# A change to a kernel

A Trainium2 kernel in raw Bass for eight cores. Each change is traced through the code before it is run; then its result is given, and at the end why.

## The inputs

From the reference program:

~~~python
kernel_name = 'mk_cond_seq_d1_seqx_r2_1c7d14'
~~~

The reference program's inputs, by name, type and shape, before any split over the cores:

~~~text
x: float32 [4, 1024, 512]
cond_1024: float32 [4, 512]
L0_cond_Wm: float32 [512, 3072]
L0_cond_bm: float32 [3072]
L0_cond_Lam_re: float32 [128]
L0_cond_Lam_im: float32 [128]
L0_cond_B_re: float32 [128, 512]
L0_cond_B_im: float32 [128, 512]
L0_cond_C_re: float32 [512, 128]
L0_cond_C_im: float32 [512, 128]
L0_cond_D_diag: float32 [512]
L0_cond_log_step: float32 [128]
L0_cond_Wc: float32 [512, 1024]
L0_cond_bc: float32 [1024]
L0_cond_W1: float32 [512, 2048]
L0_cond_b1: float32 [2048]
L0_cond_W2: float32 [2048, 512]
L0_cond_b2: float32 [512]
~~~

## The kernel

This version passes the check below. Parts that the changes do not touch are left out, as marked.

~~~python
from contextlib import ExitStack
import numpy as np
import concourse.bass as bass
from concourse import mybir
F32 = mybir.dt.float32
F32R = mybir.dt.float32r
I32 = mybir.dt.int32
ALU = mybir.AluOpType
ACT = mybir.ActivationFunctionType
P = 128
BATCH, LEN, D = 4, 1024, 512
CORES = 8
PER_SEQ = CORES // BATCH
TOK = LEN // PER_SEQ
TILES = TOK // P
HALVES = 2
HTOK = TOK // HALVES
HTILES = TILES // HALVES
STATES = 128
KD = D // P
HID = 4 * D
# ... lines 22 to 28 stand in the diff
EPS = 1e-5
# ... lines 30 to 39 stand in the diff
SM_D = SM_B1 + FT
# ... lines 41 to 48 stand in the diff
ON_GPSIMD = range(TILES - 2, TILES)
ROUND = 1.5 * 2.0 ** 23
ROUND12 = 1.5 * 2.0 ** 11
def f32_parts(value, bits):
    parts = []
    for b in bits:
        m, e = np.frexp(value)
        part = float(np.ldexp(np.round(np.ldexp(m, b)), int(e) - b))
# ... lines 57 to 62 left out
SIN_TERMS = [(-1.0) ** k * np.pi ** (2 * k + 1) / float(np.prod(np.arange(1, 2 * k + 2))) for k in range(7)]
TWICE_COS_TERMS = [2 * (-1.0) ** k * np.pi ** (2 * k) / float(np.prod(np.arange(1, 2 * k + 1))) for k in range(8)]
# ... lines 65 to 67 left out
SMALLS = SM_CONST + len(CONSTS)
def build(nc, x_in, prefix_in, cond_in, cond_row_in, small_in, mod_in, rows_in, b_in, c_in, w1_in, w2_in, out):
    with ExitStack() as ctx:
        def sb(name, shape, dt=F32, stack=ctx):
            return stack.enter_context(nc.sbuf_tensor(name, shape, dt))
        def sem(name):
            return ctx.enter_context(nc.semaphore(name))
        def overlaid(*tensors):
            with ExitStack() as stack:
                return [sb(*t, stack=stack) for t in tensors]
# ... lines 78 to 84 stand in the diff
            if g == 1:
                prefix, = overlaid(("prefix", [P, TILES, D]))
            if g == 2:
# ... lines 88 to 91 left out
        mod_w, = overlaid(("mod_w", [P, MODS, KD * D]))
# ... lines 93 to 96 left out
        b_raw = sb("b_raw", [P, KD, 2, STATES])
        c_nat, = overlaid(("c_nat", [P, KD, 2, STATES]))
        u2 = sb("u2", [P, KD, HTOK])
        c_gated = sb("c_gated", [P, 2, D])
        x = sb("x", [P, TILES, D])
        y = sb("y", [P, TILES, D])
        u_hi = sb("u_hi", [P, KD, TOK], F32R)
# ... lines 104 to 112 stand in the diff
        cond_row = sb("cond_row", [P, D])
        small = sb("small", [P, SMALLS])
        cond = sb("cond", [P, KD, STRIP])
        ff_rows = sb("ff_rows", [P, D])
        ones = sb("ones", [P, P])
        mcol = sb("mcol", [P, MODS * KD])
        par = sb("par", [P, MODS * KD])
        dcol = sb("dcol", [P, 2 * KD])
# ... lines 121 to 125 left out
        state = sb("state", [P, 16])
        col = sb("col", [P, 24])
        col_i = sb("col_i", [P, 2], I32)
        grid = sb("grid", [P, 6, RAMP])
        grid_i = sb("grid_i", [P, RAMP], I32)
        act_scratch = sb("act_scratch", [P, 1])
        bank = [ctx.enter_context(nc.psum_tensor(f"bank{m}", [P, TOK], F32)) for m in range(8)]
        small_loaded, cond_loaded, cond_row_loaded, b2_loaded = (
# ... lines 134 to 142 stand in the diff
        y_out = [sem(f"y_out{n}") for n in range(len(PIECES))]
        y_stored = [sem(f"y_stored{n}") for n in range(len(PIECES))]
# ... lines 145 to 160 stand in the diff
            sem(n) for n in ("a1_ready", "s1_ready", "skip_ready", "ff_par_ready"))
        c_scaled, c_turned, c_ready, v_ready = (sem(n) for n in ("c_scaled", "c_turned", "c_ready", "v_ready"))
# ... lines 163 to 169 stand in the diff
        w1_hi_done, w1_split, w2_hi_done, w2_split = (
            sem(n) for n in ("w1_hi_done", "w1_split", "w2_hi_done", "w2_split"))
        hid_done, gelu_done, h_hi_done, h_lo_done, h_used = (
            sem(n) for n in ("hid_done", "gelu_done", "h_hi_done", "h_lo_done", "h_used"))
        ff_col_ready, ff_diag_ready, ff_row_done, ff_row_ready = (
            sem(n) for n in ("ff_col_ready", "ff_diag_ready", "ff_row_done", "ff_row_ready"))
        y_biased, acc_done, gated = sem("y_biased"), sem("acc_done"), sem("gated")
        def tile(i):
            return slice(i * P, (i + 1) * P)
        def half(h):
            return slice(h * HTOK, (h + 1) * HTOK)
        def param(c, k):
            return par[:, c * KD + k:c * KD + k + 1]
        def params(c):
            return par[:, c * KD:(c + 1) * KD]
        def mods(c):
            return mcol[:, c * KD:(c + 1) * KD]
        def const(i):
            return small[:, SM_CONST + i:SM_CONST + i + 1]
        def c(i):
            return col[:, i:i + 1]
        def coarse(i):
            return grid[:, i, 0:COARSE].unsqueeze(2).to_broadcast([P, COARSE, FINE])
        def fine(i):
            return grid[:, i, COARSE:RAMP].unsqueeze(1).to_broadcast([P, COARSE, FINE])
        def as_grid(o):
            return o.rearrange("p (a b) -> p a b", b=FINE)
# ... lines 197 to 204 stand in the diff
            return bank[k]
        def own_b(h, part):
            return bank[OWN_B[h][part]][:, 0:HTOK]
        def pre_bank(k):
# ... lines 209 to 220 stand in the diff
            return slice(first * P, end * P)
        def hidden(step):
            return bank[step % LAG][:, tokens(step)]
# ... lines 224 to 238 stand in the diff
                part = slice(g * GROUP, (g + 1) * GROUP)
                sp.dma_start(w2_raw[:, part], w2_in[:, part]).then_inc(w2_loaded[g], 16)
# ... lines 241 to 268 stand in the diff
            sp.wait_ge(rotated_in, HALVES)
            load_w1(3)
            sp.wait_ge(ff_rows_done, 1)
            load_w2(3)
            sp.dma_start(row_b2[:], rows_in).then_inc(b2_loaded, 16)
            for n, (i, cols) in enumerate(PIECES):
                sp.wait_ge(y_out[n], 1)
                sp.dma_start(out[i, :, cols], x[:, i, cols]).then_inc(y_stored[n], 16)
            for n in range(len(PIECES)):
                sp.wait_ge(y_stored[n], 16)
        @block.gpsimd
        def _(pool):
            steps = [0]
            def side(ins):
                steps[0] += 1
                ins.then_inc(pool_step, 1)
            def then(ins):
                side(ins)
                pool.wait_ge(pool_step, steps[0])
            def ts(o, a, s1, s2=None, op0=ALU.mult, op1=ALU.add):
                then(nc.gpsimd.tensor_scalar(o, a, s1, s2, op0, ALU.bypass if s2 is None else op1))
            def tt(o, a, b, op):
                then(nc.gpsimd.tensor_tensor(o, a, b, op))
            def mul(o, a, b):
                return nc.gpsimd.tensor_tensor(o, a, b, ALU.mult)
            def add(o, a, b):
                return nc.gpsimd.tensor_tensor(o, a, b, ALU.add)
# ... lines 296 to 302 stand in the diff
            then(nc.gpsimd.tensor_copy(n, grid_i[:]))
            pool.wait_ge(small_loaded, 16)
            pool.wait_ge(dt_ready, 1)
            angle, turn = c(4), float(np.float32(1 / (2 * np.pi)))
# ... lines 307 to 314 left out
            turns, whole = grid[:, 1], grid[:, 2]
            side(nc.gpsimd.tensor_scalar(whole, n, c(5), ROUND, ALU.mult, ALU.add))
            ts(turns, n, c(5))
            ts(whole, whole, ROUND, None, ALU.subtract)
# ... lines 319 to 347 stand in the diff
                sub(w1_lo[g][:, :, part], w1_raw[g][:, :, part], w1_hi[g][:, :, part].bitcast(F32))\
                    .then_inc(w1_split, count)
            def ff_input_lo(h):
# ... lines 351 to 360 stand in the diff
                    ff_input_lo(1)
            pool.wait_ge(ff_row_ready, 1)
# ... lines 363 to 374 left out
        def _(pe):
            def product(dst, w_hi, w_lo, v_hi, v_lo, first, last):
                nc.tensor.matmul(dst, w_hi, v_hi, start=first, stop=False)
# ... lines 378 to 385 stand in the diff
                for k in range(KD):
                    pe.wait_ge(pre_u_ready, k + 1)
                    last = nc.tensor.matmul(bank[PRE_B[c]][:], b_raw[:, k, c], pre_u[:, k],
                                            start=(k == 0), stop=(k == KD - 1))
                last.then_inc(pre_b_done, 1)
            def own_b_product(h, c):
                for k in range(KD):
                    pe.wait_ge(u1_ready, k + 1)
# ... lines 394 to 407 stand in the diff
                for k in range(KD):
                    for j, c in enumerate(FF_MODS):
                        strip = slice(j * STRIP, (j + 1) * STRIP)
# ... lines 411 to 418 left out
            def wide_row(dst, done):
                for k in range(KD):
# ... lines 421 to 450 stand in the diff
                    last = nc.tensor.transpose(bank[C_BANK + part][:, tile(k)], c_nat[:, k, part], unit)
            last.then_inc(c_turned, 1)
            own_b_product(1, 1)
            def skip_product(i):
                pe.wait_ge(v_ready, i // HTILES + 1)
                pe.wait_ge(prefix_summed, 1)
                if i == C_BANK - TILES:
                    pe.wait_ge(c_ready, 2)
                for k in range(KD):
                    nc.tensor.matmul(tile_bank(i)[:, tile(k)], v[:, k, tile(i)], unit, is_transpose=True,
                                     start=(k == 0), stop=False)
            def c_product(i):
                if i == 0:
# ... lines 464 to 475 stand in the diff
            def turn_y(i):
                pe.wait_ge(y_normed, i + 1)
# ... lines 478 to 498 stand in the diff
                g, part = f // GROUP, tile(f % GROUP)
                if step >= LAG:
# ... lines 501 to 503 left out
                for j, k in enumerate((*DVE_CHUNKS, *ACT_CHUNKS)):
                    if step in (0, ALONE):
                        made, of = (u2_lo_done, DVE_CHUNKS) if k in DVE_CHUNKS else (u2_other_lo_done, ACT_CHUNKS)
                        pe.wait_ge(made, (end // HTILES - 1) * len(of) + of.index(k) + 1)
# ... lines 508 to 526 left out
                    last.then_inc(h_used, 1)
            for step in range(STEPS):
# ... lines 529 to 535 stand in the diff
                        turn_y(i)
                if step == FF_GATE_AT:
                    pe.wait_ge(ones_set, 1)
# ... lines 539 to 543 left out
        def _(act):
            steps = [0]
            def then(ins):
                steps[0] += 1
                ins.then_inc(act_step, 1)
                act.wait_ge(act_step, steps[0])
            def copy(o, a):
                return nc.scalar.activation(o, a, ACT.Copy)
            def scaled(o, a, s):
                return nc.scalar.activation(o, a, ACT.Copy, scale=s)
            def affine(o, a, s, b):
                return nc.scalar.activation(o, a, ACT.Identity, scale=s, bias=b)
# ... lines 556 to 569 left out
            unit = small[:, SM_UNIT:SM_UNIT + P]
# ... lines 571 to 574 left out
            polynomial(c(22), RATE, 6, 0)
            exponential(RADIUS, c(21), c(22), col_i[:, 1:2]).then_inc(radius_ready, 1)
# ... lines 577 to 611 stand in the diff
                for k in range(KD):
                    last = scaled(v[:, k, half(h)], u1[:, k, half(h)], dcol[:, KD + k:KD + k + 1])
                last.then_inc(v_ready, 1)
            skip_input(0)
            act.wait_ge(c_turned, 1)
# ... lines 617 to 626 stand in the diff
                elif f % GROUP == 0:
                    act.wait_ge(ff_rows_done, 1)
                act.wait_ge(w2_loaded[f // GROUP], 16)
                copy(w2_hi[:, f], w2_raw[:, f]).then_inc(w2_hi_done, 1)
            def ff_input(h):
                act.wait_ge(ff_par_ready, 1)
                act.wait_ge(y_turned, (h + 1) * HTILES)
# ... lines 634 to 645 stand in the diff
                split_w1(f)
            for f in range(W2_AHEAD):
                split_w2(f)
            ff_input(0)
            for step in range(STEPS):
                act.wait_ge(hid_done, step + 1)
                f = SCHEDULE[step][2]
                nc.scalar.activation(hidden(step), hidden(step), ACT.Gelu_apprx_tanh,
                                     bias=small[:, SM_B1 + f:SM_B1 + f + 1]).then_inc(gelu_done, 1)
# ... lines 655 to 673 left out
        def _(dve):
            steps = [0]
            def side(ins):
                steps[0] += 1
                ins.then_inc(dve_step, 1)
            def settle():
                dve.wait_ge(dve_step, steps[0])
            def then(ins):
                side(ins)
                settle()
            def tt(o, a, b, op):
                return nc.vector.tensor_tensor(o, a, b, op)
            def add(o, a, b):
                return tt(o, a, b, ALU.add)
            def sub(o, a, b):
                return tt(o, a, b, ALU.subtract)
            def mul(o, a, b):
                return tt(o, a, b, ALU.mult)
            def stt(o, a, s, b, op0, op1, **k):
                return nc.vector.scalar_tensor_tensor(o, a, s, b, op0, op1, **k)
            def ts(o, a, s1, s2, op0, op1):
                return nc.vector.tensor_scalar(o, a, s1, s2, op0, op1)
# ... lines 696 to 724 left out
            def normalize(o, a, i, n):
                return ts(o[:, i], a[:, i], moments[:, n, 0:1], rstd[:, n:n + 1], ALU.subtract, ALU.mult)
# ... lines 727 to 736 left out
            def bias(c):
                return small[:, SM_BIAS + c * KD:SM_BIAS + (c + 1) * KD]
# ... lines 739 to 761 left out
            def first_stats(tiles, loaded, a):
                for i in tiles:
                    dve.wait_ge(loaded[i % TILES], 16)
                    side(nc.vector.bn_stats(stats[:, i], a[:, i % TILES]))
                settle()
                for i in tiles:
                    side(nc.vector.bn_aggr(moments[:, i], stats[:, i]))
                settle()
            def shifts(tiles):
                return stt(shift_ln[:, tiles], moments[:, tiles, 0], -1.0, rstd[:, tiles], ALU.mult, ALU.mult)
            pre = slice(TILES, 2 * TILES)
# ... lines 773 to 818 stand in the diff
            then(mul(c(16), c(11), im))
# ... lines 820 to 854 stand in the diff
                part = half(h)
                dve.wait_ge(rotated_in, h + 1)
                if h == 0:
                    dve.wait_ge(prefix_summed, 1)
                settle()
                for j in range(2):
                    scan = z[:, j, part]
                    last = nc.vector.tensor_tensor_scan(scan, RADIUS.to_broadcast([P, HTOK]), scan, st(8 + 2 * h + j),
                                                        ALU.mult, ALU.add)
                    if j == 0:
# ... lines 865 to 883 stand in the diff
                dve.wait_ge(c_done, i + 1)
                then(add(y[:, i], x[:, i], tile_bank(i)[:]))
# ... lines 886 to 891 left out
            def second_normalize(h):
                for i in range(h * HTILES, (h + 1) * HTILES):
                    normalize(x, y, i, 2 * TILES + i).then_inc(y_normed, 1)
# ... lines 895 to 901 stand in the diff
                for j, k in enumerate(DVE_CHUNKS):
                    dve.wait_ge(dve_step, steps[0] - len(DVE_CHUNKS) + 1 + j)
                    low(u_lo[:, k, half(h)], u2[:, k], u_hi[:, k, half(h)]).then_inc(u2_lo_done, 1)
# ... lines 905 to 936 left out
            for step in range(STEPS):
                dve.wait_ge(h_hi_done, step + 1)
# ... lines 939 to 944 stand in the diff
                    second_moments(1)
                    rsqrt(second(1), 0, 5)
# ... lines 947 to 988 left out
    small = [cols(bias_all[SOURCE[c]]) for c in range(MODS)]
# ... lines 990 to 992 left out
        b, part = divmod(core, PER_SEQ)
        second = np.full((P, 1), part, np.float32)
# ... lines 995 to 1011 left out
~~~

## The check

Each version is built for the chip and then run in the instruction-level simulator with its race detector on. The run must end, and the outputs must be finite and agree with the reference within bounds. A version can fail by a data race, a semaphore race, a deadlock, NaN or inf, wrong values, a read of memory that it has not written, or a refusal by the build. The simulator fills memory that was never written with NaN and refuses most reads of bytes that still belong to an earlier tile.

## Change 1, to the kernel above

~~~diff
--- before.py
+++ after.py
@@ -22,7 +22,7 @@
 FT = HID // P
 GROUP = 4
 GROUPS = FT // GROUP
-ALONE = 7
+ALONE = 10
 SCHEDULE = [(0, HTILES if f < ALONE else TILES, f) for f in range(FT)] + [(HTILES, TILES, f) for f in range(ALONE)]
 STEPS = len(SCHEDULE)
 LAG = 2
@@ -30,10 +30,10 @@
 A1, S1, GA, F1, A2, S2, SF, GF = range(8)
 SOURCE = {A1: 1, S1: 0, GA: 2, F1: 4, A2: 6, S2: 7, SF: 3, GF: 5}
 FF_MODS = (F1, A2, S2, SF)
-LN_MODS = (A1, S1)
-ON_TENSOR = (*LN_MODS, *FF_MODS)
+SPREAD = (A1, S1, GA)
+ON_TENSOR = (*SPREAD, *FF_MODS)
 MODS = 8
-SUMMED = {c: n + 1 for n, c in enumerate((GA, GF))}
+SUMMED = {c: n + 1 for n, c in enumerate((GF,))}
 STRIP = 32
 SM_BIAS = 0
 SM_B1 = SM_BIAS + MODS * KD
@@ -41,8 +41,8 @@
 SM_RE, SM_IM, SM_STEP, SM_SECOND = (SM_D + KD + i for i in range(4))
 SM_UNIT = SM_SECOND + 1
 SM_CONST = SM_UNIT + P
-FINE = 32
-COARSE = TOK // FINE
+FINE = 16
+COARSE = HTOK // FINE
 RAMP = COARSE + FINE
 PIECES = [(i, slice(0, D)) for i in range(TILES - 2)]
 PIECES += [(TILES - 2, slice(c, c + D // 2)) for c in (0, D // 2)] + [(TILES - 1, slice(0, D))]
@@ -78,7 +78,7 @@
         w1_raw, w1_lo, w1_hi = [], [], []
         for g in range(GROUPS):
             if g == GROUPS - 1:
-                cos, sin, pre_c, pre_s = overlaid(*((n, [P, TOK]) for n in ("cos", "sin", "pre_c", "pre_s")))
+                cos, sin, pre_c, pre_s = overlaid(*((n, [P, HTOK]) for n in ("cos", "sin", "pre_c", "pre_s")))
             w1_raw += overlaid((f"w1_raw{g}", [P, KD, TOK]))
             w1_lo.append(sb(f"w1_lo{g}", [P, KD, TOK], F32R))
         for g in range(GROUPS):
@@ -104,9 +104,10 @@
         u1, = overlaid(("u1", [P, KD, TOK]))
         u_lo = sb("u_lo", [P, KD, TOK], F32R)
         h_hi, h_lo = sb("h_hi", [P, LAG, TOK], F32R), sb("h_lo", [P, LAG, TOK], F32R)
-        out_c, out_s = sb("out_c", [P, TOK]), sb("out_s", [P, TOK])
-        part_c, part_s = sb("part_c", [P, TOK]), sb("part_s", [P, TOK])
-        decay = sb("decay", [P, TOK])
+        out_c, out_s = sb("out_c", [P, HTOK]), sb("out_s", [P, HTOK])
+        part_c, part_s = sb("part_c", [P, HTOK]), sb("part_s", [P, HTOK])
+        decay = sb("decay", [P, HTOK])
+        sums = sb("sums", [P, 4, HALVES])
         diag = sb("diag", [P, KD, P])
         row_b2 = sb("row_b2", [P, D])
         ff_row = sb("ff_row", [P, D])
@@ -134,9 +135,9 @@
             sem(n) for n in ("small_loaded", "cond_loaded", "cond_row_loaded", "b2_loaded"))
         prefix_loaded = [sem(f"prefix_loaded{i}") for i in range(TILES)]
         x_loaded = [sem(f"x_loaded{i}") for i in range(TILES)]
-        mod_loaded = {c: sem(f"mod_loaded{c}") for c in range(MODS) if c not in LN_MODS}
-        a1_loaded = [sem(f"a1_loaded{k}") for k in range(KD)]
-        s1_loaded = [sem(f"s1_loaded{k}") for k in range(KD)]
+        mod_loaded = [sem(f"mod_loaded{c}") for c in range(MODS)]
+        rows_done, rows_copied, cols_turned = (
+            [sem(f"{n}{c}") for c in SPREAD] for n in ("rows_done", "rows_copied", "cols_turned"))
         b_loaded, c_loaded = sem("b_loaded"), sem("c_loaded")
         w1_loaded = [sem(f"w1_loaded{g}") for g in range(GROUPS)]
         w2_loaded = [sem(f"w2_loaded{g}") for g in range(GROUPS)]
@@ -145,16 +146,15 @@
         pool_step, dve_step, act_step = sem("pool_step"), sem("dve_step"), sem("act_step")
         ones_set = sem("ones_set")
         dt_ready, rate_clipped, radius_ready = (sem(n) for n in ("dt_ready", "rate_clipped", "radius_ready"))
-        turns_ready, grid_ready, cos_ready, sin_ready = (
-            sem(n) for n in ("turns_ready", "grid_ready", "cos_ready", "sin_ready"))
-        decay_ready, prefix_table_ready = sem("decay_ready"), sem("prefix_table_ready")
+        turns_ready = sem("turns_ready")
+        prefix_table_ready = sem("prefix_table_ready")
         gain_ready, gain_scaled, out_table_ready = (
             sem(n) for n in ("gain_ready", "gain_scaled", "out_table_ready"))
         own_rstd_ready, pre_rstd_ready = sem("own_rstd_ready"), sem("pre_rstd_ready")
-        x_normed, x_late_normed, x_low_turned, x_high_turned, u1_ready = (
-            sem(n) for n in ("x_normed", "x_late_normed", "x_low_turned", "x_high_turned", "u1_ready"))
+        x_normed, x_late_normed, x_turned, u1_ready = (
+            sem(n) for n in ("x_normed", "x_late_normed", "x_turned", "u1_ready"))
         pre_normed, pre_turned, pre_u_ready = sem("pre_normed"), sem("pre_turned"), sem("pre_u_ready")
-        mod_dve, a1_done, s1_done = sem("mod_dve"), sem("a1_done"), sem("s1_done")
+        mod_dve = sem("mod_dve")
         ff_rows_done, ff_rows_copied, ff_cols_turned, cols_biased = (
             sem(n) for n in ("ff_rows_done", "ff_rows_copied", "ff_cols_turned", "cols_biased"))
         a1_ready, s1_ready, skip_ready, ff_par_ready = (
@@ -163,7 +163,6 @@
         b_done, rotated_in = sem("b_done"), sem("rotated_in")
         pre_b_done, prefix_summed = sem("pre_b_done"), sem("prefix_summed")
         scanned, states_ready, minus_im_ready = sem("scanned"), sem("states_ready"), sem("minus_im_ready")
-        late_states_ready, late_minus_im_ready = sem("late_states_ready"), sem("late_minus_im_ready")
         c_done = sem("c_done")
         y_normed, y_turned, u2_copied, u2_hi_done, u2_lo_done, u2_other_lo_done = (
             sem(n) for n in ("y_normed", "y_turned", "u2_copied", "u2_hi_done", "u2_lo_done", "u2_other_lo_done"))
@@ -197,8 +196,8 @@
         DT, RADIUS, RATE, STEP = c(0), c(1), c(2), c(3)
         GAIN_RE, GAIN_IM, INVERSE = c(17), c(18), c(10)
         OWN_B, PRE_B = ((0, 1), (2, 3)), (4, 5)
-        A1_BANK, S1_BANK, C_BANK = 3, 2, 6
-        LOW_CHUNKS, HIGH_CHUNKS = range(KD // 2), range(KD // 2, KD)
+        C_BANK = 6
+        ROW_BANK, COL_BANK = {A1: 0, S1: 2, GA: 6}, {A1: 1, S1: 3, GA: 7}
         X_ON_VECTOR = range(TILES // 2, TILES)
         FF_ROW_BANK, FF_COL_BANK = 0, 1
         def x_bank(k):
@@ -209,12 +208,12 @@
             return bank[KD + k]
         def tile_bank(i):
             return bank[TILES + i]
-        Y_BANK = 2
+        Y_BANK = (6, 2)
         def y_turn(i, k):
             at = (k % 2) * HTOK + (i % HTILES) * P
-            return bank[Y_BANK + k // 2][:, at:at + P]
-        def y_turned_chunk(k):
-            return bank[Y_BANK + k // 2][:, (k % 2) * HTOK:(k % 2 + 1) * HTOK]
+            return bank[Y_BANK[i // HTILES] + k // 2][:, at:at + P]
+        def y_turned_chunk(h, k):
+            return bank[Y_BANK[h] + k // 2][:, (k % 2) * HTOK:(k % 2 + 1) * HTOK]
         ACT_CHUNKS, DVE_CHUNKS = range(KD // 2), range(KD // 2, KD)
         def tokens(step):
             first, end, _ = SCHEDULE[step]
@@ -224,15 +223,14 @@
         def h_part(h, step):
             return h[:, step % LAG, tokens(step)]
         FF_BANK = 2
-        NORM_SECOND_AT, TURN_SECOND_AT, LO_SECOND_AT, FF_MOD_AT, FF_GATE_AT = 0, 5, 5, 6, 12
+        STATES_SECOND_AT, C_SECOND_AT, NORM_SECOND_AT, TURN_SECOND_AT, LO_SECOND_AT = 0, 3, 4, 8, 8
+        FF_MOD_AT, FF_GATE_AT = 9, 15
         W1_AHEAD, W2_AHEAD, W1_BEFORE_INPUT = GROUP, 1, 2
         block = ctx.enter_context(nc.Block())
         @block.sync
         def _(sp):
             def load_mod(c):
                 sp.dma_start(mod_w[:, c], mod_in[c]).then_inc(mod_loaded[c], 16)
-            def chunk(k):
-                return slice(k * D, (k + 1) * D)
             def load_w1(g):
                 sp.dma_start(w1_raw[g][:], w1_in[g]).then_inc(w1_loaded[g], 16)
             def load_w2(g):
@@ -241,28 +239,26 @@
             sp.dma_start(small[:], small_in).then_inc(small_loaded, 16)
             for i in range(TILES):
                 sp.dma_start(prefix[:, i], prefix_in[i]).then_inc(prefix_loaded[i], 16)
+            sp.dma_start(cond[:], cond_in).then_inc(cond_loaded, 16)
+            load_mod(A1)
+            load_mod(S1)
+            sp.dma_start(b_raw[:], b_in).then_inc(b_loaded, 16)
             for i in range(TILES):
                 sp.dma_start(x[:, i], x_in[i]).then_inc(x_loaded[i], 16)
-            sp.dma_start(cond[:], cond_in).then_inc(cond_loaded, 16)
-            for k in range(KD):
-                sp.dma_start(mod_w[:, A1, chunk(k)], mod_in[A1, :, chunk(k)]).then_inc(a1_loaded[k], 16)
-            for k in range(KD):
-                sp.dma_start(mod_w[:, S1, chunk(k)], mod_in[S1, :, chunk(k)]).then_inc(s1_loaded[k], 16)
-            sp.dma_start(b_raw[:], b_in).then_inc(b_loaded, 16)
-            sp.dma_start(cond_row[:], cond_row_in).then_inc(cond_row_loaded, 16)
             load_mod(GA)
             sp.dma_start(c_nat[:], c_in).then_inc(c_loaded, 16)
+            load_w1(0)
             for c in FF_MODS:
                 load_mod(c)
-            load_w1(0)
-            sp.wait_ge(a1_done, 1)
+            sp.wait_ge(rows_done[SPREAD.index(A1)], 1)
             load_w2(0)
+            sp.dma_start(cond_row[:], cond_row_in).then_inc(cond_row_loaded, 16)
             load_mod(GF)
             load_w1(1)
-            sp.wait_ge(s1_done, 1)
+            sp.wait_ge(rows_done[SPREAD.index(S1)], 1)
             load_w2(1)
             load_w1(2)
-            sp.wait_ge(mod_dve, SUMMED[GA])
+            sp.wait_ge(rows_done[SPREAD.index(GA)], 1)
             load_w2(2)
             sp.wait_ge(prefix_summed, 1)
             sp.wait_ge(out_table_ready, 1)
@@ -296,7 +292,7 @@
             def sub(o, a, b):
                 return nc.gpsimd.tensor_tensor(o, a, b, ALU.subtract)
             nc.gpsimd.memset(ones[:], 1.0).then_inc(ones_set, 1)
-            im, second = (small[:, i:i + 1] for i in (SM_IM, SM_SECOND))
+            im = small[:, SM_IM:SM_IM + 1]
             side(nc.gpsimd.iota(grid_i[:, 0:COARSE], pattern=[[FINE, COARSE]], base=0, channel_multiplier=0))
             then(nc.gpsimd.iota(grid_i[:, COARSE:RAMP], pattern=[[1, FINE]], base=1, channel_multiplier=0))
             n = grid[:, 0]
@@ -319,29 +315,6 @@
             tt(turns, turns, whole, ALU.subtract)
             ts(whole, n, c(6))
             add(turns, turns, whole).then_inc(turns_ready, 1)
-            pool.wait_ge(grid_ready, 1)
-            side(mul(as_grid(cos[:]), coarse(2), fine(2)))
-            then(mul(as_grid(part_c[:]), coarse(1), fine(1)))
-            sub(cos[:], cos[:], part_c[:]).then_inc(cos_ready, 1)
-            pool.wait_ge(cos_ready, 1)
-            pool.wait_ge(sin_ready, 1)
-            side(nc.gpsimd.tensor_copy(pre_c[:, 0:1], second))
-            side(nc.gpsimd.memset(pre_s[:, 0:1], 0.0))
-            pool.wait_ge(decay_ready, 1)
-            side(mul(pre_c[:, 1:TOK], decay[:, 0:TOK - 1], cos[:, 0:TOK - 1]))
-            mul(pre_s[:, 1:TOK], decay[:, 0:TOK - 1], sin[:, 0:TOK - 1]).then_inc(prefix_table_ready, 1)
-            pool.wait_ge(gain_scaled, 4)
-            side(sub(out_c[:], out_c[:], part_c[:]))
-            add(out_s[:], out_s[:], part_s[:]).then_inc(out_table_ready, 1)
-            pool.wait_ge(out_table_ready, 1)
-            part = half(HALVES - 1)
-            pool.wait_ge(scanned, HALVES)
-            side(mul(z[:, 3, part], out_c[:, part], z[:, 1, part]))
-            then(mul(part_s[:, part], out_s[:, part], z[:, 0, part]))
-            sub(z[:, 3, part], z[:, 3, part], part_s[:, part]).then_inc(late_minus_im_ready, 1)
-            side(mul(z[:, 2, part], out_c[:, part], z[:, 0, part]))
-            then(mul(part_c[:, part], out_s[:, part], z[:, 1, part]))
-            add(z[:, 2, part], z[:, 2, part], part_c[:, part]).then_inc(late_states_ready, 1)
             def split_w1(f, count=1):
                 g, part = f // GROUP, slice(f % GROUP * P, (f % GROUP + count) * P)
                 pool.wait_ge(w1_hi_done, f + count)
@@ -351,10 +324,12 @@
                 for j, k in enumerate(ACT_CHUNKS):
                     pool.wait_ge(u2_hi_done, h * len(ACT_CHUNKS) + j + 1)
                     sub(u_lo[:, k, half(h)], u2[:, k], u_hi[:, k, half(h)].bitcast(F32)).then_inc(u2_other_lo_done, 1)
-            for f in range(GROUP):
+            pool.wait_ge(prefix_table_ready, 1)
+            for f in range(W1_BEFORE_INPUT):
                 split_w1(f)
-                if f == W1_BEFORE_INPUT - 1:
-                    ff_input_lo(0)
+            ff_input_lo(0)
+            for f in range(W1_BEFORE_INPUT, GROUP):
+                split_w1(f)
             for f in range(W1_AHEAD, FT):
                 split_w1(f)
                 if f == LO_SECOND_AT + W1_AHEAD - 1:
@@ -378,8 +353,8 @@
                 nc.tensor.matmul(dst, w_hi, v_lo, start=False, stop=False)
                 return nc.tensor.matmul(dst, w_lo, v_hi, start=False, stop=last)
             unit = small[:, SM_UNIT:SM_UNIT + P]
-            def turn(dst, src, i, chunks, done):
-                for k in chunks:
+            def turn(dst, src, i, done):
+                for k in range(KD):
                     last = nc.tensor.transpose(dst(k)[:, tile(i)], src[:, i, tile(k)], unit)
                 last.then_inc(done, 1)
             def pre_b_product(c):
@@ -394,14 +369,18 @@
                     last = nc.tensor.matmul(own_b(h, c), b_raw[:, k, c], u1[:, k, half(h)],
                                             start=(k == 0), stop=(k == KD - 1))
                 last.then_inc(b_done, 1)
-            def columns(c, to, loaded, done):
+            def spread_rows(c):
+                pe.wait_ge(mod_loaded[c], 16)
                 for k in range(KD):
-                    pe.wait_ge(loaded[k], 16)
-                    for m in range(KD):
-                        last = nc.tensor.matmul(bank[to][:, m:m + 1],
-                                                mod_w[:, c, k * D + m * P:k * D + (m + 1) * P], cond[:, k, 0:1],
-                                                start=(k == 0 and m == 0), stop=(k == KD - 1 and m == KD - 1))
-                last.then_inc(done, 1)
+                    strip = slice(k * STRIP, (k + 1) * STRIP)
+                    last = nc.tensor.matmul(bank[ROW_BANK[c]][strip, :], cond[:, k], mod_w[:, c, k * D:(k + 1) * D],
+                                            start=True, stop=True)
+                last.then_inc(rows_done[SPREAD.index(c)], 1)
+            def turn_rows(c):
+                pe.wait_ge(rows_copied[SPREAD.index(c)], 1)
+                for k in range(KD):
+                    last = nc.tensor.transpose(bank[COL_BANK[c]][:, tile(k)], ff_rows[:, tile(k)], unit)
+                last.then_inc(cols_turned[SPREAD.index(c)], 1)
             def ff_modulations():
                 for c in FF_MODS:
                     pe.wait_ge(mod_loaded[c], 16)
@@ -421,30 +400,32 @@
                     last = nc.tensor.matmul(dst[:, tile(k)], ones[:], diag[:, k], start=True, stop=True)
                 last.then_inc(done, 1)
             pe.wait_ge(small_loaded, 16)
+            pe.wait_ge(cond_loaded, 16)
+            spread_rows(A1)
             for i in range(TILES):
                 pe.wait_ge(pre_normed, i + 1)
-                turn(pre_bank, prefix, i, range(KD), pre_turned)
-            pe.wait_ge(cond_loaded, 16)
-            columns(A1, A1_BANK, a1_loaded, a1_done)
-            columns(S1, S1_BANK, s1_loaded, s1_done)
-            def x_ready(i):
+                turn(pre_bank, prefix, i, pre_turned)
+            turn_rows(A1)
+            spread_rows(S1)
+            turn_rows(S1)
+            pe.wait_ge(b_loaded, 16)
+            pre_b_product(0)
+            pe.wait_ge(pre_u_ready, KD)
+            spread_rows(GA)
+            pe.wait_ge(a1_ready, 1)
+            pe.wait_ge(s1_ready, 1)
+            for i in range(TILES):
                 if i in X_ON_VECTOR:
                     pe.wait_ge(x_late_normed, X_ON_VECTOR.index(i) + 1)
                 else:
                     pe.wait_ge(x_normed, i + 1)
-            for i in range(TILES):
-                x_ready(i)
-                turn(x_bank, y, i, LOW_CHUNKS, x_low_turned)
-            pe.wait_ge(b_loaded, 16)
-            pre_b_product(0)
-            pe.wait_ge(a1_ready, 1)
-            pe.wait_ge(s1_ready, 1)
-            for i in range(TILES):
-                turn(x_bank, y, i, HIGH_CHUNKS, x_high_turned)
+                turn(x_bank, y, i, x_turned)
+            turn_rows(GA)
             pre_b_product(1)
             for c in range(2):
                 own_b_product(0, c)
             own_b_product(1, 0)
+            pe.wait_ge(skip_ready, 1)
             for k in range(KD):
                 pe.wait_ge(c_scaled, k + 1)
                 for part in range(2):
@@ -464,12 +445,10 @@
                     pe.wait_ge(c_ready, 2)
                     pe.wait_ge(states_ready, 1)
                 if i == HTILES:
-                    pe.wait_ge(late_states_ready, 1)
+                    pe.wait_ge(states_ready, HALVES)
                 for c in range(2):
-                    if c and i < HTILES:
-                        pe.wait_ge(minus_im_ready, 1)
-                    if c and i >= HTILES:
-                        pe.wait_ge(late_minus_im_ready, 1)
+                    if c:
+                        pe.wait_ge(minus_im_ready, i // HTILES + 1)
                     last = nc.tensor.matmul(tile_bank(i)[:], z[:, 2 + c, tile(i)], c_gated[:, c], start=False,
                                             stop=(c == 1))
                 last.then_inc(c_done, 1)
@@ -478,21 +457,15 @@
                 for k in range(KD):
                     last = nc.tensor.transpose(y_turn(i, k), x[:, i, tile(k)], unit)
                 last.then_inc(y_turned, 1)
-            for i in range(TILES - HTILES):
+            for i in range(HTILES):
                 skip_product(i)
             for i in range(HTILES):
                 c_product(i)
             pe.wait_ge(rotated_in, 1)
             ff_modulations()
-            for i in range(HTILES, TILES):
-                skip_product(i)
-            pe.wait_ge(rotated_in, HALVES)
             ff_turn()
-            c_product(HTILES)
             for i in range(HTILES):
                 turn_y(i)
-            for i in range(HTILES + 1, TILES):
-                c_product(i)
             pe.wait_ge(cols_biased, 1)
             def w1_product(step):
                 first, end, f = SCHEDULE[step]
@@ -529,7 +502,13 @@
                 w1_product(step)
                 if step >= LAG:
                     w2_product(step - LAG)
+                if step == C_SECOND_AT:
+                    for i in range(HTILES, TILES):
+                        skip_product(i)
+                    for i in range(HTILES, TILES):
+                        c_product(i)
                 if step == TURN_SECOND_AT:
+                    pe.wait_ge(rotated_in, HALVES)
                     pe.wait_ge(u2_copied, len(ACT_CHUNKS))
                     pe.wait_ge(u2_lo_done, len(DVE_CHUNKS))
                     for i in range(HTILES, TILES):
@@ -577,35 +556,43 @@
             def normalize(o, a, i, n):
                 return affine(o[:, i], a[:, i], rstd[:, n:n + 1], shift_ln[:, n:n + 1])
             act.wait_ge(pre_rstd_ready, 1)
+            def spread_copy(c):
+                act.wait_ge(rows_done[SPREAD.index(c)], 1)
+                copy(ff_rows[:], bank[ROW_BANK[c]][:]).then_inc(rows_copied[SPREAD.index(c)], 1)
             for i in range(TILES):
                 normalize(prefix, prefix, i, TILES + i).then_inc(pre_normed, 1)
-            act.wait_ge(own_rstd_ready, 1)
-            for i in range(X_ON_VECTOR.start):
-                normalize(y, x, i, i).then_inc(x_normed, 1)
+                if i == 1:
+                    spread_copy(A1)
             def modulated(u, src, k, done):
                 affine(u[:, k], src(k)[:], param(A1, k), param(S1, k)).then_inc(done, 1)
+            act.wait_ge(cols_turned[SPREAD.index(A1)], 1)
+            spread_copy(S1)
             act.wait_ge(pre_turned, TILES)
             act.wait_ge(a1_ready, 1)
             act.wait_ge(s1_ready, 1)
             for k in range(KD):
                 modulated(pre_u, pre_bank, k, pre_u_ready)
-            for k in LOW_CHUNKS:
-                act.wait_ge(x_low_turned, TILES)
+            act.wait_ge(gain_ready, 1)
+            scaled(part_c[:], sin[:], GAIN_IM).then_inc(gain_scaled, 1)
+            scaled(part_s[:], cos[:], GAIN_IM).then_inc(gain_scaled, 1)
+            act.wait_ge(own_rstd_ready, 1)
+            for i in range(X_ON_VECTOR.start):
+                normalize(y, x, i, i).then_inc(x_normed, 1)
+            act.wait_ge(cols_turned[SPREAD.index(S1)], 1)
+            spread_copy(GA)
+            act.wait_ge(x_turned, TILES)
+            for k in range(KD):
                 modulated(u1, x_bank, k, u1_ready)
-            for k in HIGH_CHUNKS:
-                act.wait_ge(x_high_turned, TILES)
-                modulated(u1, x_bank, k, u1_ready)
-            act.wait_ge(gain_ready, 1)
-            act.wait_ge(cos_ready, 1)
-            scaled(out_c[:], cos[:], GAIN_RE).then_inc(gain_scaled, 1)
-            scaled(part_s[:], cos[:], GAIN_IM).then_inc(gain_scaled, 1)
-            act.wait_ge(sin_ready, 1)
-            scaled(part_c[:], sin[:], GAIN_IM).then_inc(gain_scaled, 1)
-            scaled(out_s[:], sin[:], GAIN_RE).then_inc(gain_scaled, 1)
             act.wait_ge(skip_ready, 1)
             act.wait_ge(c_loaded, 16)
             for k in range(KD):
                 scaled(c_nat[:, k], c_nat[:, k], dcol[:, k:k + 1]).then_inc(c_scaled, 1)
+            def split_w1(f, count=1):
+                g, part = f // GROUP, slice(f % GROUP * P, (f % GROUP + count) * P)
+                act.wait_ge(w1_loaded[g], 16)
+                copy(w1_hi[g][:, :, part], w1_raw[g][:, :, part]).then_inc(w1_hi_done, count)
+            for f in range(W1_BEFORE_INPUT):
+                split_w1(f)
             def skip_input(h):
                 act.wait_ge(pre_b_done, 2)
                 act.wait_ge(u1_ready, KD)
@@ -617,10 +604,6 @@
             for part in range(2):
                 copy(c_gated[:, part], bank[C_BANK + part][:]).then_inc(c_ready, 1)
             skip_input(1)
-            def split_w1(f, count=1):
-                g, part = f // GROUP, slice(f % GROUP * P, (f % GROUP + count) * P)
-                act.wait_ge(w1_loaded[g], 16)
-                copy(w1_hi[g][:, :, part], w1_raw[g][:, :, part]).then_inc(w1_hi_done, count)
             def split_w2(f):
                 if f // GROUP == GROUPS - 1:
                     act.wait_ge(mod_dve, SUMMED[GF])
@@ -634,12 +617,10 @@
                 if h:
                     act.wait_ge(u2_other_lo_done, len(ACT_CHUNKS))
                 for k in ACT_CHUNKS:
-                    affine(u2[:, k], y_turned_chunk(k), param(A2, k), param(S2, k)).then_inc(u2_copied, 1)
+                    affine(u2[:, k], y_turned_chunk(h, k), param(A2, k), param(S2, k)).then_inc(u2_copied, 1)
                 for j, k in enumerate(ACT_CHUNKS):
                     act.wait_ge(u2_copied, h * len(ACT_CHUNKS) + j + 1)
                     copy(u_hi[:, k, half(h)], u2[:, k]).then_inc(u2_hi_done, 1)
-            for f in range(W1_BEFORE_INPUT):
-                split_w1(f)
             act.wait_ge(ff_rows_done, 1)
             copy(ff_rows[:], bank[FF_ROW_BANK][:]).then_inc(ff_rows_copied, 1)
             for f in range(W1_BEFORE_INPUT, GROUP):
@@ -773,46 +754,43 @@
             first_stats(range(TILES, 2 * TILES), prefix_loaded, prefix)
             rsqrt(pre)
             shifts(pre).then_inc(pre_rstd_ready, 1)
-            own = slice(0, TILES)
-            first_stats(range(0, TILES), x_loaded, x)
-            rsqrt(own, 0, 1)
             dve.wait_ge(turns_ready, 1)
             turns, square, sn, cs = grid[:, 1], grid[:, 2], grid[:, 3], grid[:, 4]
             then(mul(square, turns, turns))
-            rsqrt(own, 1, 2)
             side(ts(cs, square, TWICE_COS_TERMS[-1], None, ALU.mult, ALU.bypass))
             side(ts(sn, square, SIN_TERMS[-1], None, ALU.mult, ALU.bypass))
             for n, cos_term in enumerate(TWICE_COS_TERMS[-2:0:-1]):
-                rsqrt(own, n + 2, n + 3)
-                dve.wait_ge(dve_step, steps[0] - 2)
+                dve.wait_ge(dve_step, steps[0] - 1)
                 side(stt(cs, cs, cos_term, square, ALU.add, ALU.mult))
                 if n < len(SIN_TERMS) - 2:
-                    dve.wait_ge(dve_step, steps[0] - 2)
+                    dve.wait_ge(dve_step, steps[0] - 1)
                     side(stt(sn, sn, SIN_TERMS[-2 - n], square, ALU.add, ALU.mult))
             settle()
             side(ts(cs, cs, TWICE_COS_TERMS[0], None, ALU.add, ALU.bypass))
-            side(stt(sn, sn, SIN_TERMS[0], turns, ALU.add, ALU.mult))
-            rsqrt(own, len(TWICE_COS_TERMS), RSQRT_OPS)
-            shifts(own).then_inc(own_rstd_ready, 1)
+            then(stt(sn, sn, SIN_TERMS[0], turns, ALU.add, ALU.mult))
             side(mul(turns, cs, sn))
             then(mul(sn, sn, sn))
-            dve.wait_ge(own_rstd_ready, 1)
-            ts(grid[:, 2], sn, -2.0, 1.0, ALU.mult, ALU.add).then_inc(grid_ready, 1)
-            for i in X_ON_VECTOR:
-                normalize(y, x, i, i).then_inc(x_late_normed, 1)
-            dve.wait_ge(a1_done, 1)
-            stt(params(A1), bank[A1_BANK][:, 0:KD], 1.0, bias(A1), ALU.add, ALU.add).then_inc(a1_ready, 1)
-            dve.wait_ge(s1_done, 1)
-            add(params(S1), bank[S1_BANK][:, 0:KD], bias(S1)).then_inc(s1_ready, 1)
-            dve.wait_ge(grid_ready, 1)
+            then(ts(grid[:, 2], sn, -2.0, 1.0, ALU.mult, ALU.add))
+            def spread_sum(c):
+                dve.wait_ge(cols_turned[SPREAD.index(c)], 1)
+                parts = bank[COL_BANK[c]][:].rearrange("p (k j r) -> p k j r", k=KD, r=STRIP)[:, :, :, 0]
+                then(nc.vector.tensor_reduce(mods(c), parts, mybir.AxisListType.X, ALU.add))
             dve.wait_ge(radius_ready, 1)
+            dve.wait_ge(ones_set, 1)
+            side(nc.vector.tensor_tensor_scan(decay[:], RADIUS.to_broadcast([P, HTOK]),
+                                              ones[:, 0:1].to_broadcast([P, HTOK]),
+                                              small[:, SM_SECOND:SM_SECOND + 1], ALU.mult, ALU.mult))
+            side(mul(as_grid(cos[:]), coarse(2), fine(2)))
+            then(mul(as_grid(part_c[:]), coarse(1), fine(1)))
+            side(sub(cos[:], cos[:], part_c[:]))
+            spread_sum(A1)
+            stt(params(A1), mods(A1), 1.0, bias(A1), ALU.add, ALU.add).then_inc(a1_ready, 1)
+            side(mul(as_grid(sin[:]), coarse(1), fine(2)))
+            then(mul(as_grid(part_s[:]), coarse(2), fine(1)))
+            then(add(sin[:], sin[:], part_s[:]))
             first_sin, first_cos = (grid[:, j, COARSE:COARSE + 1] for j in (1, 2))
-            side(mul(as_grid(sin[:]), coarse(1), fine(2)))
-            side(mul(as_grid(part_s[:]), coarse(2), fine(1)))
             side(ts(c(11), first_cos, RADIUS, 1.0, ALU.mult, ALU.subtract))
-            side(mul(c(12), first_sin, RADIUS))
-            settle()
-            add(sin[:], sin[:], part_s[:]).then_inc(sin_ready, 1)
+            then(mul(c(12), first_sin, RADIUS))
             side(mul(c(13), c(11), re))
             side(mul(c(14), c(12), im))
             side(mul(c(15), c(12), re))
@@ -820,35 +798,58 @@
             side(add(c(13), c(13), c(14)))
             then(sub(c(15), c(15), c(16)))
             side(ts(GAIN_RE, c(13), INVERSE, 2.0, ALU.mult, ALU.mult))
-            ts(GAIN_IM, c(15), INVERSE, 2.0, ALU.mult, ALU.mult).then_inc(gain_ready, 1)
-            dve.wait_ge(ones_set, 1)
-            nc.vector.tensor_tensor_scan(decay[:], RADIUS.to_broadcast([P, TOK]), ones[:, 0:1].to_broadcast([P, TOK]),
-                                         small[:, SM_SECOND:SM_SECOND + 1], ALU.mult, ALU.mult)\
-                .then_inc(decay_ready, 1)
-            dve.wait_ge(cond_row_loaded, 16)
-            modulation(GA)
-            dve.wait_ge(mod_dve, SUMMED[GA])
-            then(add(dcol[:, 0:KD], mods(GA), bias(GA)))
-            mul(dcol[:, KD:2 * KD], dcol[:, 0:KD], d_col).then_inc(skip_ready, 1)
+            then(ts(GAIN_IM, c(15), INVERSE, 2.0, ALU.mult, ALU.mult))
+            spread_sum(S1)
+            add(params(S1), mods(S1), bias(S1)).then_inc(s1_ready, 1)
+            own = slice(0, TILES)
+            first_stats(range(0, TILES), x_loaded, x)
+            rsqrt(own)
+            shifts(own).then_inc(own_rstd_ready, 1)
+            for i in X_ON_VECTOR:
+                normalize(y, x, i, i).then_inc(x_late_normed, 1)
+            SPAN_C, SPAN_S, SPAN_MINUS_S = c(21), c(22), c(23)
+            last_of = slice(HTOK - 1, HTOK)
+            side(nc.vector.tensor_copy(pre_c[:, 0:1], small[:, SM_SECOND:SM_SECOND + 1]))
+            side(nc.vector.memset(pre_s[:, 0:1], 0.0))
+            side(mul(pre_c[:, 1:HTOK], decay[:, 0:HTOK - 1], cos[:, 0:HTOK - 1]))
+            side(mul(pre_s[:, 1:HTOK], decay[:, 0:HTOK - 1], sin[:, 0:HTOK - 1]))
+            side(mul(SPAN_C, decay[:, last_of], cos[:, last_of]))
+            side(mul(SPAN_S, decay[:, last_of], sin[:, last_of]))
+            stt(SPAN_MINUS_S, decay[:, last_of], -1.0, sin[:, last_of], ALU.mult, ALU.mult)\
+                .then_inc(prefix_table_ready, 1)
+            dve.wait_ge(prefix_table_ready, 1)
+            settle()
             def st(i):
                 return state[:, i:i + 1]
-            dve.wait_ge(prefix_table_ready, 1)
-            for j, (part, table) in enumerate(((0, pre_c), (0, pre_s), (1, pre_c), (1, pre_s))):
+            for part in range(2):
                 dve.wait_ge(pre_b_done, part + 1)
-                side(stt(z[:, j], bank[PRE_B[part]][:], 1.0, table[:], ALU.mult, ALU.mult, accum_out=st(j)))
+                for j, table in enumerate((pre_c, pre_s)):
+                    for h in range(HALVES):
+                        side(stt(z[:, 2 * part + j, half(h)], bank[PRE_B[part]][:, half(h)], 1.0, table[:],
+                                 ALU.mult, ALU.mult, accum_out=sums[:, 2 * part + j, h:h + 1]))
+                if part == 0:
+                    dve.wait_ge(gain_scaled, 1)
+                    side(stt(out_c[:], cos[:], GAIN_RE, part_c[:], ALU.mult, ALU.subtract))
+                    dve.wait_ge(gain_scaled, 2)
+                    stt(out_s[:], sin[:], GAIN_RE, part_s[:], ALU.mult, ALU.add).then_inc(out_table_ready, 1)
+                    spread_sum(GA)
+                    then(add(dcol[:, 0:KD], mods(GA), bias(GA)))
+                    mul(dcol[:, KD:2 * KD], dcol[:, 0:KD], d_col).then_inc(skip_ready, 1)
             settle()
-            side(sub(st(8), st(0), st(3)))
-            stt(st(9), st(2), -1.0, st(1), ALU.mult, ALU.subtract).then_inc(prefix_summed, 1)
+            side(sub(state[:, 0:2], sums[:, 0], sums[:, 3]))
+            then(stt(state[:, 2:4], sums[:, 2], -1.0, sums[:, 1], ALU.mult, ALU.subtract))
+            side(stt(st(4), st(1), SPAN_C, st(0), ALU.mult, ALU.add))
+            then(stt(st(5), st(3), SPAN_C, st(2), ALU.mult, ALU.add))
+            side(stt(st(8), st(3), SPAN_S, st(4), ALU.mult, ALU.add))
+            stt(st(9), st(1), SPAN_MINUS_S, st(5), ALU.mult, ALU.add).then_inc(prefix_summed, 1)
             def rotate_in(h):
                 part = half(h)
                 dve.wait_ge(b_done, 2 * h + 1)
-                dve.wait_ge(sin_ready, 1)
-                dve.wait_ge(cos_ready, 1)
-                side(mul(z[:, 0, part], own_b(h, 0), cos[:, part]))
-                side(mul(z[:, 1, part], own_b(h, 0), sin[:, part]))
+                side(mul(z[:, 0, part], own_b(h, 0), cos[:]))
+                side(mul(z[:, 1, part], own_b(h, 0), sin[:]))
                 dve.wait_ge(b_done, 2 * h + 2)
-                side(mul(z[:, 2, part], own_b(h, 1), sin[:, part]))
-                then(mul(z[:, 3, part], own_b(h, 1), cos[:, part]))
+                side(mul(z[:, 2, part], own_b(h, 1), sin[:]))
+                then(mul(z[:, 3, part], own_b(h, 1), cos[:]))
                 side(add(z[:, 0, part], z[:, 0, part], z[:, 2, part]))
                 sub(z[:, 1, part], z[:, 1, part], z[:, 3, part]).then_inc(rotated_in, 1)
             def recur(h):
@@ -865,19 +866,25 @@
                         side(last)
                 last.then_inc(scanned, 1)
                 dve.wait_ge(scanned, h + 1)
+            def carry():
+                z0, z1 = (z[:, j, HTOK - 1:HTOK] for j in range(2))
+                side(mul(st(6), z1, sin[:, last_of]))
+                then(mul(st(7), z0, sin[:, last_of]))
+                side(stt(st(10), z0, cos[:, last_of], st(6), ALU.mult, ALU.add))
+                side(stt(st(11), z1, cos[:, last_of], st(7), ALU.mult, ALU.subtract))
+            def states_of(h):
+                part = half(h)
+                dve.wait_ge(out_table_ready, 1)
+                side(mul(z[:, 2, part], out_c[:], z[:, 0, part]))
+                then(mul(part_c[:], out_s[:], z[:, 1, part]))
+                add(z[:, 2, part], z[:, 2, part], part_c[:]).then_inc(states_ready, 1)
+                side(mul(z[:, 3, part], out_c[:], z[:, 1, part]))
+                then(mul(part_s[:], out_s[:], z[:, 0, part]))
+                sub(z[:, 3, part], z[:, 3, part], part_s[:]).then_inc(minus_im_ready, 1)
             rotate_in(0)
             recur(0)
-            side(nc.vector.tensor_copy(state[:, 10:12], z[:, 0:2, HTOK - 1:HTOK].rearrange("p c o -> p (c o)")))
-            dve.wait_ge(out_table_ready, 1)
-            part = half(0)
-            side(mul(z[:, 2, part], out_c[:, part], z[:, 0, part]))
-            then(mul(part_c[:, part], out_s[:, part], z[:, 1, part]))
-            add(z[:, 2, part], z[:, 2, part], part_c[:, part]).then_inc(states_ready, 1)
-            side(mul(z[:, 3, part], out_c[:, part], z[:, 1, part]))
-            then(mul(part_s[:, part], out_s[:, part], z[:, 0, part]))
-            sub(z[:, 3, part], z[:, 3, part], part_s[:, part]).then_inc(minus_im_ready, 1)
-            rotate_in(1)
-            recur(1)
+            states_of(0)
+            carry()
             def second(h):
                 return slice(2 * TILES + h * HTILES, 2 * TILES + (h + 1) * HTILES)
             def residual(i):
@@ -895,7 +902,7 @@
             def ff_input(h):
                 dve.wait_ge(y_turned, (h + 1) * HTILES)
                 for k in DVE_CHUNKS:
-                    side(ts(u2[:, k], y_turned_chunk(k), param(A2, k), param(S2, k), ALU.mult, ALU.add))
+                    side(ts(u2[:, k], y_turned_chunk(h, k), param(A2, k), param(S2, k), ALU.mult, ALU.add))
                 for k in DVE_CHUNKS:
                     dve.wait_ge(dve_step, steps[0] - 1)
                     side(nc.vector.tensor_copy(u_hi[:, k, half(h)], u2[:, k]))
@@ -939,6 +946,12 @@
                 low(h_part(h_lo, step), hidden(step), h_part(h_hi, step)).then_inc(h_lo_done, 1)
                 if step + W2_AHEAD < FT:
                     split_w2(step + W2_AHEAD)
+                if step == STATES_SECOND_AT:
+                    rotate_in(1)
+                if step == STATES_SECOND_AT + 1:
+                    recur(1)
+                if step == STATES_SECOND_AT + 2:
+                    states_of(1)
                 if NORM_SECOND_AT <= step < NORM_SECOND_AT + HTILES:
                     residual(HTILES + step - NORM_SECOND_AT)
                 if step == NORM_SECOND_AT + HTILES:
~~~

### Trace

1. Hunks in diff order.
- ALONE 7→10, so STEPS grows to 26.
- SPREAD = (A1, S1, GA) goes to TensorE. SUMMED keeps only GF, with count 1.
- FINE=16, COARSE=HTOK//FINE=16, so RAMP=32. cos, sin, pre_c, pre_s, out_*, part_* and decay shrink to HTOK=256; `sums` [P,4,2] is new.
- Semaphores: mod_loaded becomes a list; rows_done, rows_copied, cols_turned are added; grid_ready, cos_ready, sin_ready, decay_ready, x_low/high_turned, a1_done, s1_done and late_* are dropped. gain_ready, gain_scaled and out_table_ready stay declared.
- Banks: ROW_BANK 0/2/6, COL_BANK 1/3/7, Y_BANK (6,2).
- SP: load order and gates change. Pool: table work is removed. PE: spread_rows/turn_rows, and the second half of C moves into the step loop. ACT: spread copies are added, gains move earlier. DVE: tables, sums, carry and states_of are added.

2. Spread product shapes. `cond[:, k]` is [128,32] stationary and the moving slice has 512 columns, so each matmul fills one 32-partition strip of `bank[ROW_BANK[c]]`. Four strips cover all 128 partitions. `copy(ff_rows[:], bank[...])` is [128,512] and `ff_rows` is [P,D]. Each transpose puts 4 strips × 32 on the free axis, and `"p (k j r) -> p k j r"` at r=0 leaves [P,4,4], reduced over j. This is the sum over contraction chunks; one PSUM input is legal on VectorE.

3. Is `ff_rows` overwritten while a transpose reads it? ACT's copy of S1 follows `act.wait_ge(cols_turned[SPREAD.index(A1)], 1)`, and GA's follows the S1 one. The FF copy follows `ff_rows_done`, which PE issues after turn_rows(GA); matmuls complete in program order. This is ordered.

4. Banks on PE. Row A1 is in bank 0, prefix turns use 4–7, column A1 is in 1, row S1 in 2, column S1 in 3. Before x turns enter 0–3, PE waits a1_ready and s1_ready, which follow the reads of banks 1 and 3; rows_copied covers 0 and 2. Row GA in bank 6 and column GA in bank 7 follow `pe.wait_ge(pre_u_ready, KD)`. The c_nat turns into 6 and 7 follow skip_ready, after spread_sum(GA). These accesses are ordered.

5. SP gates. Does `load_w1(1)` after rows_done[A1] land on prefix? `prefix` is overlaid under `if g == 1:` in the second group loop, which opens after the w1_raw/w1_lo loop has ended, so it does not sit in w1_raw1. The rest of that loop is left out. w2 loads 0, 1 and 2 follow rows_done of A1, S1 and GA, the last TensorE readers of those mod_w slices.

6. Sin/cos polynomial. Each round issues cs, then sn, with `dve.wait_ge(dve_step, steps[0] - 1)` before each. At n=0, cs waits until its own seed is complete and sn may be pending; then sn waits likewise. At n=5 only cs runs and n=4's cs is complete. Grid positions are 16a+1..16a+16, reaching 256 = HTOK, so the tables are right in size and in the angle sums.

7. Prefix sums. sums q0..q3 hold part×table, by half. state[0:2]=q0−q3 is Re, state[2:4]=−q2−q1 is −Im. Combining with λ^256=C+iS gives Re0+C·Re1+S·M1 and M0+C·M1−S·Re1, which the `st(8)` and `st(9)` lines compute. The arithmetic holds.

8. Waits paired with removed increments, starting with the gains. ACT now runs:
`act.wait_ge(gain_ready, 1)`
`scaled(part_c[:], sin[:], GAIN_IM).then_inc(gain_scaled, 1)`
The removed DVE line was `ts(GAIN_IM, c(15), INVERSE, 2.0, ALU.mult, ALU.mult).then_inc(gain_ready, 1)`. Its replacement is `then(ts(GAIN_IM, c(15), INVERSE, 2.0, ALU.mult, ALU.mult))`. Does `then` raise gain_ready? On DVE, `then` is `side(ins)` plus `settle()`, and `side` does `ins.then_inc(dve_step, 1)`. Only dve_step rises.

9. Does another printed line raise gain_ready? The lines after it are `spread_sum(S1)`, then `add(params(S1), mods(S1), bias(S1)).then_inc(s1_ready, 1)`, then own statistics with own_rstd_ready; the next table increment is prefix_table_ready. Pool's printed increments are pool_step, ones_set, turns_ready, w1_split and u2_other_lo_done; ACT's printed increments include radius_ready and gain_scaled; PE's are done/turned counters and h_used. None names gain_ready. Its only increment shown was the removed one, so the value stays 0.

10. Following the consequence. ACT passes pre_rstd_ready, normalises the prefix, copies A1 and S1 rows and issues four pre_u chunks (pre_u_ready=4). It then stops at gain_ready ≥ 1 with 0. Behind it stand `normalize(y, x, i, i)` for tiles 0 and 1, the GA copy and every u1 chunk.

11. PE: pre_b_product(0) completes, pre_b_done=1, spread_rows(GA) runs, and at tile 0 it waits `x_normed` ≥ 1, which ACT never reaches. DVE: it completes own normalisation and tables, meets pre_b_done 1, issues four part-0 stt instructions, then stops at `dve.wait_ge(gain_scaled, 1)`, which only ACT raises. Even past that point spread_sum(GA) would need ACT's copy. SP passes rows_done[GA] and stops at prefix_summed. Pool passes prefix_table_ready and stops at w1_hi_done, also ACT's. No engine can free ACT.

12. Remaining removed waits. `dve.wait_ge(cond_row_loaded, 16)` left with modulation(GA), and GF's modulation remains. The GF load is a later DMA on the same queue; the Trainium skill's DMA page states that the same queue does not order completions. Whether a left-out line waits on it is not shown. That read is in any case behind DVE's stop, so it would not be met first.

13. Second half in the loop. rotate_in(1) is at DVE step 0, recur(1) at 1, states_of(1) at 2. PE's c_product(2) at step 3 needs states_ready 2, reachable since hid_done for steps 0–2 precedes it. Residuals fall at steps 4 and 5, and turn_y(2) at 8 waits rotated_in 2. `load_w1(3)` waits rotated_in 2, after carry's cos/sin reads have settled. No cycle appears there, but none of it is reached.

14. Weighing. The orphaned wait in steps 8–11 holds on every schedule and comes early, before own states, FF or any output. The cond_row read is only possible and later. The forecast is a hang: ACT waiting on gain_ready, DVE on gain_scaled, PE on x_normed.

Verdict before the run: it deadlocks (chance of passing: 2 in 100).

### Result

The version deadlocked.

~~~text
DeadlockException: Deadlock detected!
simulate(): machine quiescent with 68 timeline(s) still parked — deadlock:
  core 0 I-1073: parked on SemWait { wait: SyncWait { sync_type: semaphore, id: 158, ant_name: Some("gain_ready"), wait_mode: sem_ge_imm, wait_value: Some(1), wait_reg: None }, receive_overhead_ns: 8 }
  core 0 I-144: parked on SemWait { wait: SyncWait { sync_type: semaphore, id: 197, ant_name: Some("w1_hi_done"), wait_mode: sem_ge_imm, wait_value: Some(1), wait_reg: None }, receive_overhead_ns: 35 }
  core 0 I-1524: parked on SemWait { wait: SyncWait { sync_type: semaphore, id: 159, ant_name: Some("gain_scaled"), wait_mode: sem_ge_imm, wait_value: Some(1), wait_reg: None }, receive_overhead_ns: 7 }
[cut]
~~~

## Trying a fix

Steps 8 to 11 found it: I-1073 is ACT's wait for gain_ready 1, I-1524 DVE's for gain_scaled 1, I-144 Pool's for w1_hi_done 1; the other 65 parked timelines are cut. The GAIN_IM write must raise gain_ready. Step 12's lost cond_row_loaded wait likely needs restoring too.

~~~diff
--- before.py
+++ after.py
@@ -799,5 +799,5 @@
             then(sub(c(15), c(15), c(16)))
             side(ts(GAIN_RE, c(13), INVERSE, 2.0, ALU.mult, ALU.mult))
-            then(ts(GAIN_IM, c(15), INVERSE, 2.0, ALU.mult, ALU.mult))
+            ts(GAIN_IM, c(15), INVERSE, 2.0, ALU.mult, ALU.mult).then_inc(gain_ready, 1)
             spread_sum(S1)
             add(params(S1), mods(S1), bias(S1)).then_inc(s1_ready, 1)
@@ -886,4 +886,5 @@
             states_of(0)
             carry()
+            dve.wait_ge(cond_row_loaded, 16)
             def second(h):
                 return slice(2 * TILES + h * HTILES, 2 * TILES + (h + 1) * HTILES)
~~~

ACT reads only GAIN_IM, `sin` and `cos`; both tables are settled before the GAIN_IM write, whose completion now frees ACT. GAIN_RE still settles through dve_step before DVE uses it. The cond_row wait needs only a DMA issued after rows_done of A1, so it closes no cycle, and it stands before any left-out place where GF can be summed. The second half inside the step loop, with its bank mapping, is the main remaining risk. Chance of passing: 82 in 100.

The patched version deadlocked.

~~~text
DeadlockException: Deadlock detected!
simulate(): machine quiescent with 18 timeline(s) still parked — deadlock:
  core 0 I-1242: parked on SemWait { wait: SyncWait { sync_type: semaphore, id: 170, ant_name: Some("mod_dve"), wait_mode: sem_ge_imm, wait_value: Some(1), wait_reg: None }, receive_overhead_ns: 4 }
  core 0 I-1748: parked on SemWait { wait: SyncWait { sync_type: semaphore, id: 199, ant_name: Some("w2_hi_done"), wait_mode: sem_ge_imm, wait_value: Some(13), wait_reg: None }, receive_overhead_ns: 7 }
  core 0 I-1750: parked on DeviceAcquire { device: Engine { engine: DVE, component: WAIT_STAGE }, role: OTHER, parts: DeviceParts { mask: 65535, mode: 0 } }
  core 0 I-1752: parked on DeviceAcquire { device: Engine { engine: DVE, component: WAIT_STAGE }, role: OTHER, parts: DeviceParts { mask: 65535, mode: 0 } }
[cut]
~~~

### A second try, on top of the first

The first fault is gone: no uncut line names gain_ready or gain_scaled. Another shows that it hid. I-1748 is DVE waiting for w2_hi_done 13, that is split_w2(12), which `step + W2_AHEAD < FT` puts at step 11. I-1242 waits for mod_dve 1: ACT's split_w2(12) has 12 // GROUP equal to GROUPS - 1, so it waits for SUMMED[GF] before it can raise that count. The GF sum is DVE's own work and is left out; the remaining parked lines are cut. Likely it is spread over steps from FF_MOD_AT, perhaps one per chunk: from 6 it ends at 9, from 9 at 12, behind the wait at step 11. The change moved FF_MOD_AT by three while the split of chunk 12 stayed at step 11. The sum must end by step 10. Starting it at 6 supplies that; dropping ACT's wait would not be sound.

~~~diff
--- before.py
+++ after.py
@@ -225,5 +225,5 @@
         FF_BANK = 2
         STATES_SECOND_AT, C_SECOND_AT, NORM_SECOND_AT, TURN_SECOND_AT, LO_SECOND_AT = 0, 3, 4, 8, 8
-        FF_MOD_AT, FF_GATE_AT = 9, 15
+        FF_MOD_AT, FF_GATE_AT = 6, 15
         W1_AHEAD, W2_AHEAD, W1_BEFORE_INPUT = GROUP, 1, 2
         block = ctx.enter_context(nc.Block())
~~~

The GF sum starts at step 6 as in the passing kernel, so mod_dve should reach 1 before DVE's step 11, and ACT can then finish split_w2(12). The last step of SP's GF load needs only rows_done of A1, and cond_row is already waited for. The gate stays at 15, after the sum. The risks are left-out lines: the sum may hang on FF_GATE_AT instead, or its scratch may meet the second half's normalisation, which now falls near it. Chance of passing: 77 in 100.

The patched version passed the check.

The run confirms the two cures together; the patched version was not run on a chip. That the GF sum is spread over steps, and its end at 9 or 12, was a guess at left-out lines, as was calling ACT's wait needed. The added `cond_row_loaded` wait was never tested alone and may be more order than needed. Starting the sum at 6 gives up the later placement. Splitting chunk 12 later might be another cure, but the split would have to move on ACT as well as on DVE, since ACT stops at its own wait for `mod_dve`; this was not tried.

## Why change 1 failed

The deciding rule comes from the code: a wait needs an increment of its own semaphore, and `then` raises only `dve_step`. Before the change, `.then_inc(gain_ready, 1)` on the GAIN_IM instruction protected ACT's wait.

The second fault has its own rule: work that a wait depends on must stand, in its engine's program order, before the point where that engine itself waits for the result. DVE sums GF, ACT's split of W2 chunk 12 needs that sum, and DVE needs that split at step 11. Starting the sum at step 6 kept it ahead of that point in the passing kernel. The start at step 9 let its end fall behind: DVE stopped at step 11 while `mod_dve` was still below 1, and the start at 6 is the only line that the last patch alters. How the sum is spread over the steps stands in left-out lines.

The Trainium skill's page on debugging hangs lists unsatisfiable semaphore waits as a cause, so a chip would hang too (not run).

The trace in hindsight. Steps 8 and 9 decided the first deadlock and hold, by pairing the surviving wait on `gain_ready` with the increment removed from DVE; steps 10 and 11 hold as well, and followed it to the waits for `gain_scaled` and `w1_hi_done` that the message names.

Step 9 rested on printed lines only, and the message settles that no left-out line raised `gain_ready` before the machine stopped. Step 12 left open whether a left-out line waits on `cond_row_loaded`. The patched version adds such a wait, so the runs do not settle it.

Step 13 found no cycle in the second half's waits, and its lines for that half are unchanged in the patched version, which passed. It did not follow `FF_MOD_AT` against `split_w2(12)`, where the run of the first try then stopped. The trace named only the first of two deadlocks.

To carry over. When a change moves instructions between engines or rewraps them in a helper such as `then`, list each named semaphore whose `then_inc` vanished and check that every wait still standing on it has another increment. When it moves a step number, also check that the work still ends before its own engine waits for something that depends on it.
